# Hand-synchronised macaron block (FFN, windowed attention, FFN): reuse order of the shared projection PSUM bank across attention turns, and the GpSimd normalisation step

A Trainium2 kernel in raw Bass, reviewed for correctness before it was run.

## The reference

~~~python
import numpy as np
import jax
import jax.numpy as jnp
def _softmax(x, axis=-1):
    return jax.nn.softmax(x, axis=axis)
def _gelu(x):
    return jax.nn.gelu(x, approximate=True)
def _silu(x):
    return jax.nn.silu(x)
def _sigmoid(x):
    return jax.nn.sigmoid(x)
def _layernorm(x, axis=-1, eps=1e-05):
    m = jnp.mean(x, axis=axis, keepdims=True)
    v = jnp.var(x, axis=axis, keepdims=True)
    return (x - m) / jnp.sqrt(v + eps)
def _scatter_add(tgt, idx, src, axis=0):
    return tgt.at[idx].add(src)
def _segment_sum(src, seg, n):
    return jax.ops.segment_sum(src, seg, n)
kernel_name = 'mk_macaron_d1_jaxref_r8_bf0d4b'
def setup_inputs(seed: int=0):
    np.random.seed(seed)
    _w = jnp.asarray
    def _L0_attn_setup():
        import jax, jax.numpy as jnp
        import numpy as np
        DIM = 128
        HEADS = 16
        HEAD_DIM = 64
        WINDOW = 64
        key = jax.random.key(seed)
        ks = jax.random.split(key, 9)
        s = lambda fan_in: 1.0 / np.sqrt(fan_in)
        x = jax.random.normal(ks[0], (2, 256, DIM), dtype=jnp.float32)
        W1 = jax.random.uniform(ks[1], (DIM, DIM), jnp.float32, -s(DIM), s(DIM))
        b1 = jax.random.uniform(ks[2], (DIM,), jnp.float32, -s(DIM), s(DIM))
        W2 = jax.random.uniform(ks[3], (DIM, DIM), jnp.float32, -s(DIM), s(DIM))
        b2 = jax.random.uniform(ks[4], (DIM,), jnp.float32, -s(DIM), s(DIM))
        Wg = jax.random.uniform(ks[5], (3 * HEADS * HEAD_DIM, DIM), jnp.float32, -s(DIM), s(DIM))
        bg = jax.random.uniform(ks[6], (3 * HEADS * HEAD_DIM,), jnp.float32, -s(DIM), s(DIM))
        Wo = jax.random.uniform(ks[7], (DIM, HEADS * HEAD_DIM), jnp.float32, -s(HEADS * HEAD_DIM), s(HEADS * HEAD_DIM))
        bo = jax.random.uniform(ks[8], (DIM,), jnp.float32, -s(HEADS * HEAD_DIM), s(HEADS * HEAD_DIM))
        return {'x': x, 'W1': W1, 'b1': b1, 'W2': W2, 'b2': b2, 'Wg': Wg, 'bg': bg, 'Wo': Wo, 'bo': bo}
    _L0_attn_in = _L0_attn_setup()
    def _L0_ffn_setup():
        import jax, jax.numpy as jnp
        import numpy as np
        DIM = 128
        HIDDEN = 384
        SCALE = 1.0 / 127.0
        def _dequant(w_int, dtype):
            return w_int.astype(dtype) * jnp.asarray(SCALE, dtype)
        key = jax.random.key(seed)
        k_x, k_g, k_u, k_d = jax.random.split(key, 4)
        x = jax.random.normal(k_x, (4, 256, DIM), dtype=jnp.float32)
        w_gate = jax.random.randint(k_g, (HIDDEN, DIM), -127, 128, dtype=jnp.int32)
        w_up = jax.random.randint(k_u, (HIDDEN, DIM), -127, 128, dtype=jnp.int32)
        w_down = jax.random.randint(k_d, (DIM, HIDDEN), -127, 128, dtype=jnp.int32)
        return {'x': x, 'w_gate': w_gate, 'w_up': w_up, 'w_down': w_down}
    _L0_ffn_in = _L0_ffn_setup()
    _d = {'L0_attn_x': _L0_attn_in['x'], 'L0_attn_W1': _L0_attn_in['W1'], 'L0_attn_b1': _L0_attn_in['b1'], 'L0_attn_W2': _L0_attn_in['W2'], 'L0_attn_b2': _L0_attn_in['b2'], 'L0_attn_Wg': _L0_attn_in['Wg'], 'L0_attn_bg': _L0_attn_in['bg'], 'L0_attn_Wo': _L0_attn_in['Wo'], 'L0_attn_bo': _L0_attn_in['bo'], 'L0_ffn_w_gate': _L0_ffn_in['w_gate'], 'L0_ffn_w_up': _L0_ffn_in['w_up'], 'L0_ffn_w_down': _L0_ffn_in['w_down']}
    _x0 = _d['L0_attn_x']
    _d['L0_attn_x'] = jax.random.normal(jax.random.fold_in(jax.random.key(seed), 1), (4, 1024, 128), dtype=_x0.dtype)
    del _x0
    return _d
def reference(L0_attn_x, L0_attn_W1, L0_attn_b1, L0_attn_W2, L0_attn_b2, L0_attn_Wg, L0_attn_bg, L0_attn_Wo, L0_attn_bo, L0_ffn_w_gate, L0_ffn_w_up, L0_ffn_w_down):
    def _L0_attn_ref(x, W1, b1, W2, b2, Wg, bg, Wo, bo):
        import jax, jax.numpy as jnp
        import numpy as np
        DIM = 128
        HEADS = 16
        HEAD_DIM = 64
        WINDOW = 64
        b, n, _ = x.shape
        h = jax.nn.silu(x @ W1.T + b1) @ W2.T + b2
        qkv = h @ Wg.T + bg
        q, k, v = jnp.split(qkv, 3, axis=-1)
        reshape = lambda t: t.reshape(b, n, HEADS, HEAD_DIM).transpose(0, 2, 1, 3)
        q, k, v = (reshape(q), reshape(k), reshape(v))
        dots = jnp.einsum('bhid,bhjd->bhij', q, k) * HEAD_DIM ** (-0.5)
        i = jnp.arange(n)[:, None]
        j = jnp.arange(n)[None, :]
        mask = j >= i + WINDOW
        dots = jnp.where(mask, -jnp.inf, dots)
        attn = jax.nn.softmax(dots, axis=-1)
        out = jnp.einsum('bhij,bhjd->bhid', attn, v)
        out = out.transpose(0, 2, 1, 3).reshape(b, n, HEADS * HEAD_DIM)
        return out @ Wo.T + bo
    def _L0_ffn_ref(x, w_gate, w_up, w_down):
        import jax, jax.numpy as jnp
        import numpy as np
        DIM = 128
        HIDDEN = 384
        SCALE = 1.0 / 127.0
        def _dequant(w_int, dtype):
            return w_int.astype(dtype) * jnp.asarray(SCALE, dtype)
        wg = _dequant(w_gate, x.dtype)
        wu = _dequant(w_up, x.dtype)
        wd = _dequant(w_down, x.dtype)
        gate = jnp.einsum('bsd,hd->bsh', x, wg)
        up = jnp.einsum('bsd,hd->bsh', x, wu)
        h = jax.nn.silu(gate) * up
        return jnp.einsum('bsh,dh->bsd', h, wd)
    x = L0_attn_x
    x = x + 0.5 * _L0_ffn_ref(_layernorm(x, axis=-1), L0_ffn_w_gate, L0_ffn_w_up, L0_ffn_w_down)
    x = x + _L0_attn_ref(_layernorm(x, axis=-1), L0_attn_W1, L0_attn_b1, L0_attn_W2, L0_attn_b2, L0_attn_Wg, L0_attn_bg, L0_attn_Wo, L0_attn_bo)
    x = x + 0.5 * _L0_ffn_ref(_layernorm(x, axis=-1), L0_ffn_w_gate, L0_ffn_w_up, L0_ffn_w_down)
    return x
_drawn_inputs = setup_inputs
def setup_inputs(seed=0):
    import zlib
    import numpy as np
    out = dict(_drawn_inputs(seed))
    spreads = {}
    factors = {'L0_attn_W1': 8.0,
     'L0_attn_b1': 8.0,
     'L0_attn_W2': 8.0,
     'L0_attn_b2': 8.0,
     'L0_attn_Wg': 8.0,
     'L0_attn_bg': 8.0,
     'L0_attn_Wo': 8.0,
     'L0_attn_bo': 8.0}
    for name, (base, spread) in spreads.items():
        noise = np.random.default_rng([zlib.crc32(name.encode()), seed]).standard_normal(out[name].shape)
        drawn = base * np.exp(spread * noise) if base else spread * noise
        out[name] = jnp.asarray(drawn.astype(out[name].dtype))
    for name, factor in factors.items():
        out[name] = (out[name] * factor).astype(out[name].dtype)
    return out
~~~

## The kernel before

This version failed with a data race:

~~~text
PsumBankConflict: PSUM bank conflict (core 0): Activation READ(banks) and the earlier PE WRITE(banks) both use PSUM bank 7, partitions 0-31, and nothing orders them: the earlier instruction is PE instruction #303 and engine Activation is only synchronized with PE instructions through #298. Two engines may not access one 2048-byte PSUM bank within the same 32-partition quadrant at the same time, reads included and whether or not their bytes overlap (here partitions 0-127 on PE and 0-127 on Activation): the bank is one single-ported RAM per partition and the hardware does not arbitrate. On trn2 the NEFF runs to completion and NRT reports TRAINIUM_NC_ERROR_TYPE_PSUM_COLLISION (NRT_EXEC_COMPLETED_WITH_ERR, code 1004), a colliding read can return corrupted data and a colliding Activation or DVE write is mostly dropped; measured for every pairing of a PE write, an Activation read or write and a DVE read or write in one block, clean across quadrants and across banks. Order the two with a semaphore wait, or put them on different banks. (neuron-cc's scheduler fences such pairs, in a pass concourse does not run; Tile serializes the accesses to each PSUM bank.)
Prior Instruction I-2554 :  PE Matmult wait:S[wo_added]>=3 out=[dt.float32@banks_set+3584:[[4096, 128], [1, 512]]] in=[dt.float32@hslot1_set:[[1024, 128], [1, 512]], dt.float32@wslot1_set:[[384, 128], [1, 128]]] start_tensor_calc=True stop_tensor_calc=True tile_size=(128, 128) tile_position=(0, 0)  update:S[proj]++1
[cut]
~~~

~~~python
from contextlib import ExitStack
import concourse.bass as bass
from concourse import mybir
F32 = mybir.dt.float32
F32R = mybir.dt.float32r
BF16 = mybir.dt.bfloat16
I32 = mybir.dt.int32
ALU = mybir.AluOpType
ACT = mybir.ActivationFunctionType
AX = mybir.AxisListType
P = 128
BANK = 512
MASKED = -3.0e38
EPS = 1e-5
class Tally:
    def __init__(self, sem, events, step=1):
        self.sem, self.events, self.step = sem, list(events), step
        self.per_pass = len(self.events) * step
    def after(self, event, turn):
        return (turn + 1) * self.per_pass + (self.events.index(event) + 1) * self.step
    def before(self, event, turn):
        return turn * self.per_pass + (self.events.index(event) + 1) * self.step
def macaron(nc, x, w1t, b1, w2t, b2, wqkvt, bqk, bv, wot, bo, wgatet, wupt, wdownt, out):
    TOK, D = x.shape
    BATCH, N = 4, TOK // 4
    DH, WINDOW = 64, 64
    PAIRS = wot.shape[0] // P
    TURNS = BATCH * PAIRS
    HID = wgatet.shape[1]
    HB = HID // P
    FS = 1.0 / 127.0
    CH = 512
    CHUNKS = TOK // CH
    CT = CH // P
    assert D == P and N == 1024 and CH == BANK
    STEPS = N // P
    width = [min(c * P + P + WINDOW, N) for c in range(STEPS)]
    blocks = [-(-w // P) for w in width]
    groups = [-(-2 * n // 4) for n in blocks]
    T_LAG, PV_LAG = 2, 3
    HEADS = "AB"
    SCORE = (0, 2)
    TRANSPOSED = (4, 5)
    ATTEND = 6
    MISC = 7
    JOBS = {0: ["k0"], 1: ["o2", "q0"], 2: ["k1"], 3: ["o3", "q1"], 4: ["v0"], 5: ["o0"], 6: ["v1"], 7: ["o1"]}
    JOB_ORDER = [(c, job) for c in range(STEPS) for job in JOBS[c]]
    T_BANK = {"ln1": 1, "ln2": 7}
    DOWN = 0
    WORK = 7
    def mask_pieces(c):
        lo, hi = c * P + WINDOW, width[c]
        cuts = [lo] + [b for b in (BANK,) if lo < b < hi] + [hi]
        return [(a // BANK, a % BANK, a - lo, b - a) for a, b in zip(cuts, cuts[1:])]
    with ExitStack() as ctx:
        def sb(name, shape, dt=F32):
            return ctx.enter_context(nc.sbuf_tensor(name, shape, dt))
        def sem(name):
            return ctx.enter_context(nc.semaphore(name))
        ident = sb("ident", [P, P])
        ident16 = sb("ident16", [P, P], BF16)
        mask16 = sb("mask16", [P, P], BF16)
        w1_sb = sb("w1_sb", [P, P])
        w2_sb = sb("w2_sb", [P, P])
        b1_sb = sb("b1_sb", [P, 1])
        b2_sb = sb("b2_sb", [P, 1])
        bqk_sb = sb("bqk_sb", [P, PAIRS, 2])
        bv_sb = sb("bv_sb", [P, PAIRS])
        bo_row = sb("bo_row", [1, P])
        ones_row = sb("ones_row", [1, P])
        bo_all = sb("bo_all", [P, P])
        wo_sb = sb("wo_sb", [P, PAIRS, P])
        wff = sb("wff", [P, 2 * HB, P], F32R)
        wdn = sb("wdn", [P, HB, P])
        xres = sb("xres", [P, TOK // P * D])
        h_sb = sb("h_sb", [P, TOK])
        probs = {(c, h): sb(f"probs{c}{h}", [P, blocks[c] * P]) for c in range(STEPS) for h in range(2)}
        probst = [sb(f"probst{k}", [P, 2 * STEPS, P]) for k in range(2)]
        negmax = sb("negmax", [P, STEPS, 2])
        sums = sb("sums", [P, STEPS, 2])
        recips = sb("recips", [P, STEPS, 2])
        qt = [sb(f"qt{r}", [P, N]) for r in range(2)]
        kt = [sb(f"kt{r}", [P, N]) for r in range(2)]
        vs = [sb(f"vs{r}", [P, STEPS, P]) for r in range(2)]
        attn = sb("attn", [P, STEPS, P])
        hslot = [sb(f"hslot{r}", [P, N]) for r in range(2)]
        wslot = [sb(f"wslot{r}", [P, 3, P]) for r in range(2)]
        bslot = [sb(f"bslot{r}", [P, 2]) for r in range(2)]
        LNS = ["ln1", "ln2"]
        xn = {ln: sb(f"xn_{ln}", [P, CT, D]) for ln in LNS}
        stats = {ln: sb(f"stats_{ln}", [P, CT, 6]) for ln in LNS}
        mv = {ln: sb(f"mv_{ln}", [P, CT, 2]) for ln in LNS}
        rstd = {ln: sb(f"rstd_{ln}", [P, CT]) for ln in LNS}
        veps = {ln: sb(f"veps_{ln}", [P, CT]) for ln in LNS}
        mhalf = sb("mhalf", [P, CT])
        xth = sb("xth", [P, 2, CH], F32R)
        gated = sb("gated", [P, HB, CH])
        hidden = sb("hidden", [P, HB, CH])
        x2t = sb("x2t", [P, CH])
        y1 = sb("y1", [P, CH])
        iload = sb("iload", [P, 3 * HID], I32)
        bvx = probst[0][:, 0:PAIRS, :]
        banks = ctx.enter_context(nc.psum_tensor("banks", [P, 8, BANK], F32))
        ints_loaded = sem("ints_loaded")
        x_loaded = sem("x_loaded")
        loaded = sem("loaded")
        consts = sem("consts")
        weights_ready = sem("weights_ready")
        gp_const = sem("gp_const")
        zeroed = sem("zeroed")
        bq_scaled = sem("bq_scaled")
        bvx_ready = sem("bvx_ready")
        bo_done = sem("bo_done")
        stored = sem("stored")
        idle = sem("idle")
        class Phase:
            pass
        def phase(name, lns):
            t = Phase()
            T = lambda n, ev, step=1: Tally(sem(f"{name}_{n}"), ev, step)
            t.stat = {ln: T(f"stat_{ln}", [f"{s}{k}" for s in "sa" for k in range(CT)]) for ln in lns}
            t.rstd = {ln: T(f"rstd_{ln}", ["e", "r"]) for ln in lns}
            t.norm = {ln: T(f"norm_{ln}", ["n"]) for ln in lns}
            t.tr = {ln: T(f"tr_{ln}", ["t"]) for ln in lns}
            t.copied = {ln: T(f"copied_{ln}", ["c"]) for ln in lns}
            t.xlo = T("xlo", ["l"])
            t.gu = T("gu", [f"g{j}" for j in range(HB)] + [f"u{j}" for j in range(HB)])
            t.silu = T("silu", [f"g{j}" for j in range(HB)])
            t.hid = T("hid", [f"h{j}" for j in range(HB)])
            t.down = T("down", ["d"])
            t.x1 = T("x1", ["x"])
            t.biased = T("biased", ["b"])
            t.m1 = T("m1", ["m"])
            t.y1 = T("y1", ["y"])
            t.m2 = T("m2", ["m"])
            t.h = T("h", ["h"])
            return t
        pa, pd = phase("a", LNS), phase("d", LNS[:1])
        T = lambda n, ev, step=1: Tally(sem(n), ev, step)
        by_head = [f"{c}{h}" for c in range(STEPS) for h in HEADS]
        scored = T("scored", by_head)
        maxed = T("maxed", by_head)
        exped = T("exped", by_head)
        inverted = T("inverted", range(STEPS))
        normed = T("normed", by_head)
        turned = T("turned", [(c, g) for c in range(STEPS) for g in range(groups[c])])
        taken = [T("taken_vector", [(c, g) for c in range(STEPS) for g in range(0, groups[c], 2)]),
                 T("taken_scalar", [(c, g) for c in range(STEPS) for g in range(1, groups[c], 2)])]
        attended = T("attended", range(STEPS))
        attn_out = T("attn_out", range(STEPS))
        proj = T("proj", ["k0", "q0", "k1", "q1", "v0", "v1"])
        qk_done = T("qk_done", ["k0", "q0", "k1", "q1"])
        v_done = T("v_done", ["v0", "v1"])
        wo_done = T("wo_done", ["o0", "o1", "o2", "o3"])
        wo_added = T("wo_added", ["o0", "o1", "o2", "o3"])
        slots = T("slots", ["h", "w", "b"], 16)
        credits = {
            "sync": [slots],
            "vector": [maxed, inverted, taken[0], v_done, wo_added],
            "scalar": [exped, taken[1], attn_out, qk_done],
            "tensor": [scored, turned, attended, proj, wo_done],
            "gpsimd": [normed],
        }
        for t in (pa, pd):
            credits["vector"] += [*t.stat.values(), *t.norm.values(), t.xlo, t.hid, t.x1]
            credits["gpsimd"] += [*t.rstd.values(), t.biased]
            credits["tensor"] += [*t.tr.values(), t.gu, t.down, t.m1, t.m2]
            credits["scalar"] += [*t.copied.values(), t.silu, t.y1, t.h]
        def give_credits(eng, name):
            for t in credits[name]:
                eng.sem_inc(t.sem, t.per_pass)
        def half(h):
            return slice(DH * h, DH * h + DH)
        def back(i, c, lag):
            return (i, c - lag) if c >= lag else (i - 1, c - lag + STEPS)
        def job_turn(job, c, i):
            return i + 1 if job[0] in "kqv" else i - 1 if job in ("o2", "o3") else i
        block = ctx.enter_context(nc.Block())
        @block.sync
        def _(sp):
            give_credits(sp, "sync")
            for dst, src in ((iload[:, 0:HID], wgatet), (iload[:, HID:2 * HID], wupt),
                             (iload[:, 2 * HID:3 * HID].rearrange("p (j n) -> p j n", j=HB), wdownt.rearrange("(j p) n -> p j n", p=P))):
                sp.dma_start(dst, src).then_inc(ints_loaded, 16)
            x_src = x.rearrange("(k p) d -> p k d", p=P)
            resident = xres[:].rearrange("p (k d) -> p k d", d=D)
            half_tiles = TOK // P // 2
            for k in range(2):
                tiles = slice(k * half_tiles, (k + 1) * half_tiles)
                sp.dma_start(resident[:, tiles, :], x_src[:, tiles, :]).then_inc(x_loaded, 16)
            for dst, src in (
                (w1_sb[:], w1t), (w2_sb[:], w2t), (b1_sb[:], b1), (b2_sb[:], b2),
                (bqk_sb[:], bqk.rearrange("p (g t) -> p g t", t=2)), (bv_sb[:], bv),
                (wo_sb[:], wot.rearrange("(g p) n -> p g n", p=P)), (bo_row[:], bo),
            ):
                sp.dma_start(dst, src).then_inc(loaded, 16)
            w_src = wqkvt.rearrange("p (t g n) -> p t g n", t=3, n=P)
            def load_slots(n, r):
                h_at = sp.snap((n // PAIRS) * N) if not isinstance(n, int) else 0
                g_at = sp.snap(n % PAIRS) if not isinstance(n, int) else n
                if not isinstance(n, int):
                    sp.wait_ge(proj.sem, proj.after("v1", n - 2))
                    sp.wait_ge(qk_done.sem, qk_done.after("q1", n - 2))
                if not (isinstance(n, int) and n == 0):
                    sp.wait_ge(slots.sem, slots.after("b", n - 1))
                sp.dma_start(hslot[r][:], h_sb[:, bass.ds(h_at, N)]).then_inc(slots.sem, 16)
                sp.dma_start(wslot[r][:].unsqueeze(2), w_src[:, :, bass.ds(g_at, 1), :]).then_inc(slots.sem, 16)
                sp.dma_start(bslot[r][:].unsqueeze(1), bqk_sb[:, bass.ds(g_at, 1), :]).then_inc(slots.sem, 16)
            sp.wait_ge(bq_scaled, 1)
            sp.wait_ge(pa.h.sem, pa.h.after("h", N // CH - 1))
            load_slots(0, 0)
            load_slots(1, 1)
            sp.wait_ge(pa.h.sem, pa.h.after("h", CHUNKS - 1))
            with sp.Fori(0, TURNS // 2 - 1) as i:
                load_slots(i * 2 + 2, 0)
                load_slots(i * 2 + 3, 1)
            out_dst = out.rearrange("(k p) d -> p k d", p=P)
            with sp.Fori(0, CHUNKS) as t:
                at = sp.snap(t * CT)
                sp.wait_ge(pd.x1.sem, pd.x1.after("x", t))
                sp.dma_start(out_dst[:, bass.ds(at, CT), :], resident[:, bass.ds(at, CT), :]).then_inc(stored, 16)
            sp.wait_ge(stored, 16 * CHUNKS)
        @block.gpsimd
        def _(pool):
            give_credits(pool, "gpsimd")
            nc.gpsimd.memset(ident[:], 0.0).then_inc(gp_const, 1)
            nc.gpsimd.memset(mask16[:], 0.0).then_inc(gp_const, 1)
            nc.gpsimd.memset(mhalf[:], -0.5).then_inc(gp_const, 1)
            pool.wait_ge(gp_const, 3)
            nc.gpsimd.affine_select(out=ident[:], in_=ident[:], compare_op=ALU.not_equal, fill=1.0, base=0,
                                    pattern=[[-1, P]], channel_multiplier=1).then_inc(gp_const, 1)
            nc.gpsimd.affine_select(out=mask16[:], in_=mask16[:], compare_op=ALU.is_ge, fill=MASKED, base=-1,
                                    pattern=[[-1, P]], channel_multiplier=1).then_inc(gp_const, 1)
            pool.wait_ge(gp_const, 5)
            nc.gpsimd.tensor_copy(ident16[:], ident[:]).then_inc(gp_const, 1)
            pool.wait_ge(gp_const, 6)
            def rstd_of(t, ln, turn):
                pool.wait_ge(t.stat[ln].sem, t.stat[ln].after(f"a{CT - 1}", turn))
                pool.sem_inc(idle, 1)
                nc.gpsimd.tensor_scalar(veps[ln][:], mv[ln][:, :, 1], EPS, None, ALU.add).then_inc(t.rstd[ln].sem, 1)
                pool.wait_ge(t.rstd[ln].sem, t.rstd[ln].after("e", turn))
                nc.gpsimd.tensor_tensor(rstd[ln][:], veps[ln][:], mhalf[:], ALU.pow).then_inc(t.rstd[ln].sem, 1)
            def add_bias(turn, at):
                pool.wait_ge(pa.norm["ln2"].sem, pa.norm["ln2"].after("n", turn))
                here = xres[:, bass.ds(at, CT * D)].rearrange("p (k d) -> p k d", d=D)
                nc.gpsimd.tensor_tensor(here, here, bo_all[:].unsqueeze(1).to_broadcast([P, CT, P]), ALU.add).then_inc(pa.biased.sem, 1)
            rstd_of(pa, "ln1", 0)
            rstd_of(pa, "ln1", 1)
            for c in range(STEPS):
                if width[c] < blocks[c] * P:
                    for h in range(2):
                        nc.gpsimd.memset(probs[c, h][:, width[c]:], 0.0).then_inc(zeroed, 1)
            pool.wait_ge(bo_done, 2)
            with pool.Fori(1, CHUNKS - 1) as t:
                at = pool.snap((t - 1) * CH)
                rstd_of(pa, "ln2", t - 1)
                rstd_of(pa, "ln1", t + 1)
                add_bias(t - 1, at)
            for t in range(CHUNKS - 2, CHUNKS):
                rstd_of(pa, "ln2", t)
                add_bias(t, t * CH)
            def normalise(c, i):
                pool.wait_ge(inverted.sem, inverted.after(c, i))
                for h in range(2):
                    here = probs[c, h][:, 0:width[c]]
                    nc.gpsimd.tensor_scalar(here, here, recips[:, c, h:h + 1], None, ALU.mult).then_inc(normed.sem, 1)
            with pool.Fori(0, TURNS) as i:
                for c in range(STEPS):
                    normalise(c, i)
            rstd_of(pd, "ln1", 0)
            with pool.Fori(1, CHUNKS) as t:
                rstd_of(pd, "ln1", t)
        @block.scalar
        def _(act):
            give_credits(act, "scalar")
            def copy_transposed(t, ln, turn):
                act.wait_ge(t.tr[ln].sem, t.tr[ln].after("t", turn))
                if ln == "ln1":
                    act.wait_ge(t.gu.sem, t.gu.before(f"u{HB - 1}", turn))
                    nc.scalar.activation(xth[:, 0, :], banks[:, T_BANK[ln], :], ACT.Copy).then_inc(t.copied[ln].sem, 1)
                else:
                    act.wait_ge(t.m1.sem, t.m1.before("m", turn))
                    nc.scalar.activation(x2t[:], banks[:, T_BANK[ln], :], ACT.Copy).then_inc(t.copied[ln].sem, 1)
            def silus(t, turn):
                for j in range(HB):
                    act.wait_ge(t.gu.sem, t.gu.after(f"g{j}", turn))
                    act.wait_ge(t.hid.sem, t.hid.before(f"h{j}", turn))
                    nc.scalar.activation(gated[:, j, :], banks[:, 1 + j, :], ACT.Silu, scale=FS).then_inc(t.silu.sem, 1)
            def mlp(turn, at):
                act.wait_ge(pa.m1.sem, pa.m1.after("m", turn))
                nc.scalar.activation(y1[:], banks[:, T_BANK["ln2"], :], ACT.Silu, bias=b1_sb[:]).then_inc(pa.y1.sem, 1)
                act.wait_ge(pa.m2.sem, pa.m2.after("m", turn))
                nc.scalar.activation(h_sb[:, bass.ds(at, CH)], banks[:, T_BANK["ln2"], :], ACT.Identity, bias=b2_sb[:]).then_inc(pa.h.sem, 1)
            copy_transposed(pa, "ln1", 0)
            silus(pa, 0)
            copy_transposed(pa, "ln1", 1)
            act.wait_ge(bo_done, 1)
            nc.scalar.activation(bo_all[:], banks[:, WORK, 0:P], ACT.Copy).then_inc(bo_done, 1)
            with act.Fori(1, CHUNKS - 1) as t:
                at_last = act.snap((t - 1) * CH)
                silus(pa, t)
                copy_transposed(pa, "ln2", t - 1)
                copy_transposed(pa, "ln1", t + 1)
                mlp(t - 1, at_last)
            silus(pa, CHUNKS - 1)
            for t in range(CHUNKS - 2, CHUNKS):
                copy_transposed(pa, "ln2", t)
                mlp(t, t * CH)
            def queries_keys(name, n, r):
                kind, j = name[0], int(name[1])
                act.wait_ge(proj.sem, proj.after(name, n))
                dst = (qt if kind == "q" else kt)[r][:, j * BANK:(j + 1) * BANK]
                if kind == "q":
                    done = nc.scalar.activation(dst, banks[:, MISC, :], ACT.Identity, bias=bslot[r][:, 0:1], scale=DH ** -0.5)
                else:
                    done = nc.scalar.activation(dst, banks[:, MISC, :], ACT.Identity, bias=bslot[r][:, 1:2])
                done.then_inc(qk_done.sem, 1)
            def exps(c, i):
                act.wait_ge(turned.sem, turned.after((c, groups[c] - 1), i - 1))
                for h in range(2):
                    act.wait_ge(maxed.sem, maxed.after(f"{c}{HEADS[h]}", i))
                    src = banks[:, SCORE[h]:SCORE[h] + 2, :].rearrange("p b n -> p (b n)")[:, 0:width[c]]
                    nc.scalar.activation(probs[c, h][:, 0:width[c]], src, ACT.Exp, bias=negmax[:, c, h:h + 1],
                                         accum_out=sums[:, c, h:h + 1]).then_inc(exped.sem, 1)
            def take(c, g, i):
                act.wait_ge(turned.sem, turned.after((c, g), i))
                act.wait_ge(attended.sem, attended.after(*reversed(back(i, c, 2))))
                w = min(4, 2 * blocks[c] - 4 * g)
                nc.scalar.activation(probst[c % 2][:, 4 * g:4 * g + w, :].rearrange("p t q -> p (t q)"),
                                     banks[:, TRANSPOSED[g % 2], 0:w * P], ACT.Copy).then_inc(taken[1].sem, 1)
            def attention_out(c, i):
                act.wait_ge(attended.sem, attended.after(c, i))
                act.wait_ge(wo_done.sem, wo_done.after(f"o{c // 2}", i - 1))
                nc.scalar.activation(attn[:, c, :], banks[:, ATTEND, 0:P], ACT.Copy).then_inc(attn_out.sem, 1)
            def step(c, i, r, carry=True, here=True, more=True):
                ti, tc = back(i, c, T_LAG)
                ai, ac = back(i, c, PV_LAG)
                turning = c < STEPS + T_LAG and (carry or c >= T_LAG)
                if turning and groups[tc] > 1:
                    take(tc, 1, ti)
                if here:
                    exps(c, i)
                if carry or c >= PV_LAG:
                    attention_out(ac, ai)
                if turning and groups[tc] > 3:
                    take(tc, 3, ti)
                if more:
                    for job in JOBS[c]:
                        if job[0] in "kq":
                            queries_keys(job, i + 1, 1 - r)
            for name in qk_done.events:
                queries_keys(name, 0, 0)
            for c in range(STEPS):
                step(c, 0, 0, carry=False)
            with act.Fori(0, TURNS // 2 - 1) as i2:
                for c in range(STEPS):
                    step(c, i2 * 2 + 1, 1)
                for c in range(STEPS):
                    step(c, i2 * 2 + 2, 0)
            for c in range(STEPS):
                step(c, TURNS - 1, 1, more=False)
            for c in range(PV_LAG):
                tail_step = c
                ti, tc = back(TURNS, c, T_LAG)
                ai, ac = back(TURNS, c, PV_LAG)
                if c < T_LAG:
                    take(tc, 1, ti)
                attention_out(ac, ai)
                if c < T_LAG:
                    take(tc, 3, ti)
            copy_transposed(pd, "ln1", 0)
            with act.Fori(0, CHUNKS - 1) as t:
                silus(pd, t)
                copy_transposed(pd, "ln1", t + 1)
            silus(pd, CHUNKS - 1)
        @block.vector
        def _(dve):
            give_credits(dve, "vector")
            nc.vector.memset(ones_row[:], 1.0).then_inc(consts, 1)
            nc.vector.memset(bvx, 1.0).then_inc(consts, 1)
            dve.wait_ge(consts, 2)
            dve.wait_ge(ints_loaded, 16 * 3)
            nc.vector.tensor_copy(wff[:], iload[:, 0:2 * HID].rearrange("p (j n) -> p j n", n=P)).then_inc(weights_ready, 1)
            nc.vector.tensor_copy(wdn[:], iload[:, 2 * HID:3 * HID].rearrange("p (j n) -> p j n", n=P)).then_inc(weights_ready, 1)
            def statistics(t, ln, turn, at):
                dve.wait_ge(t.rstd[ln].sem, t.rstd[ln].before("r", turn))
                if ln == "ln2":
                    dve.wait_ge(t.x1.sem, t.x1.after("x", turn))
                for k in range(CT):
                    nc.vector.bn_stats(stats[ln][:, k, :], xres[:, bass.ds(at + k * D, D)]).then_inc(t.stat[ln].sem, 1)
                dve.wait_ge(t.stat[ln].sem, t.stat[ln].after(f"s{CT - 1}", turn))
                dve.sem_inc(idle, 1)
                for k in range(CT):
                    nc.vector.bn_aggr(mv[ln][:, k, :], stats[ln][:, k, :]).then_inc(t.stat[ln].sem, 1)
            def layernorm(t, ln, turn, at):
                dve.wait_ge(t.tr[ln].sem, t.tr[ln].before("t", turn))
                dve.wait_ge(t.rstd[ln].sem, t.rstd[ln].after("r", turn))
                for k in range(CT):
                    last = nc.vector.tensor_scalar(xn[ln][:, k, :], xres[:, bass.ds(at + k * D, D)], mv[ln][:, k, 0:1],
                                                   rstd[ln][:, k:k + 1], ALU.subtract, ALU.mult)
                last.then_inc(t.norm[ln].sem, 1)
            def low(t, turn):
                dve.wait_ge(t.copied["ln1"].sem, t.copied["ln1"].after("c", turn))
                nc.vector.tensor_tensor(xth[:, 1, :], banks[:, T_BANK["ln1"], :], xth[:, 0, :], ALU.subtract).then_inc(t.xlo.sem, 1)
            def gate(t, turn):
                for j in range(HB):
                    dve.wait_ge(t.silu.sem, t.silu.after(f"g{j}", turn))
                    dve.wait_ge(t.gu.sem, t.gu.after(f"u{j}", turn))
                    dve.wait_ge(t.down.sem, t.down.before("d", turn))
                    nc.vector.tensor_tensor(hidden[:, j, :], gated[:, j, :], banks[:, 1 + HB + j, :], ALU.mult).then_inc(t.hid.sem, 1)
            def residual(t, turn, at):
                dve.wait_ge(t.down.sem, t.down.after("d", turn))
                here = xres[:, bass.ds(at, CT * D)]
                nc.vector.scalar_tensor_tensor(out=here, in0=banks[:, DOWN, :], scalar=0.5 * FS * FS, in1=here,
                                               op0=ALU.mult, op1=ALU.add).then_inc(t.x1.sem, 1)
            dve.wait_ge(x_loaded, 16 * 2)
            statistics(pa, "ln1", 0, 0)
            layernorm(pa, "ln1", 0, 0)
            statistics(pa, "ln1", 1, CH)
            low(pa, 0)
            layernorm(pa, "ln1", 1, CH)
            dve.wait_ge(loaded, 16 * 8)
            for g in range(PAIRS):
                nc.vector.tensor_scalar(bvx[:, g, :], bvx[:, g, :], bv_sb[:, g:g + 1], None, ALU.mult).then_inc(bvx_ready, 1)
            nc.vector.tensor_scalar(bqk_sb[:, :, 0], bqk_sb[:, :, 0], DH ** -0.5, None, ALU.mult).then_inc(bq_scaled, 1)
            gate(pa, 0)
            low(pa, 1)
            residual(pa, 0, 0)
            with dve.Fori(1, CHUNKS - 1) as t:
                at_last, at, at_next = dve.snap((t - 1) * CH), dve.snap(t * CH), dve.snap((t + 1) * CH)
                statistics(pa, "ln2", t - 1, at_last)
                statistics(pa, "ln1", t + 1, at_next)
                layernorm(pa, "ln2", t - 1, at_last)
                layernorm(pa, "ln1", t + 1, at_next)
                gate(pa, t)
                low(pa, t + 1)
                residual(pa, t, at)
            t = CHUNKS - 1
            statistics(pa, "ln2", t - 1, (t - 1) * CH)
            layernorm(pa, "ln2", t - 1, (t - 1) * CH)
            gate(pa, t)
            residual(pa, t, t * CH)
            statistics(pa, "ln2", t, t * CH)
            layernorm(pa, "ln2", t, t * CH)
            dve.wait_ge(pa.biased.sem, pa.biased.after("b", CHUNKS - 1))
            def row_max(c, i):
                for h in range(2):
                    dve.wait_ge(scored.sem, scored.after(f"{c}{HEADS[h]}", i))
                    src = banks[:, SCORE[h]:SCORE[h] + 2, :].rearrange("p b n -> p (b n)")[:, 0:width[c]]
                    nc.vector.tensor_reduce(negmax[:, c, h:h + 1], src, AX.X, ALU.max, negate=True).then_inc(maxed.sem, 1)
            def invert(c, i):
                dve.wait_ge(exped.sem, exped.after(f"{c}B", i))
                nc.vector.reciprocal(recips[:, c, :], sums[:, c, :]).then_inc(inverted.sem, 1)
            def take(c, g, i):
                dve.wait_ge(turned.sem, turned.after((c, g), i))
                dve.wait_ge(attended.sem, attended.after(*reversed(back(i, c, 2))))
                w = min(4, 2 * blocks[c] - 4 * g)
                nc.vector.tensor_copy(probst[c % 2][:, 4 * g:4 * g + w, :].rearrange("p t q -> p (t q)"),
                                      banks[:, TRANSPOSED[g % 2], 0:w * P]).then_inc(taken[0].sem, 1)
            def values(name, n, r):
                j = int(name[1])
                dve.wait_ge(proj.sem, proj.after(name, n))
                nc.vector.tensor_copy(vs[r][:, 4 * j:4 * j + 4, :].rearrange("p m d -> p (m d)"), banks[:, MISC, :]).then_inc(v_done.sem, 1)
            def add_output(name, i):
                j = int(name[1])
                at = (i // PAIRS) * N + j * 2 * P
                at = at if isinstance(at, int) else dve.snap(at)
                dve.wait_ge(wo_done.sem, wo_done.after(name, i))
                dve.wait_ge(wo_added.sem, wo_added.after(name, i - 1))
                here = xres[:, bass.ds(at, 2 * P)]
                nc.vector.tensor_tensor(here, banks[:, MISC, 0:2 * P], here, ALU.add).then_inc(wo_added.sem, 1)
            def step(c, i, r, carry=True, more=True):
                ti, tc = back(i, c, T_LAG)
                turning = carry or c >= T_LAG
                row_max(c, i)
                if turning:
                    take(tc, 0, ti)
                for job in JOBS[c]:
                    if job[0] == "o" and (carry or job in ("o0", "o1")):
                        add_output(job, job_turn(job, c, i))
                if turning and groups[tc] > 2:
                    take(tc, 2, ti)
                invert(c, i)
                for job in JOBS[c]:
                    if job[0] == "v" and more:
                        values(job, i + 1, 1 - r)
            values("v0", 0, 0)
            values("v1", 0, 0)
            for c in range(STEPS):
                step(c, 0, 0, carry=False)
            with dve.Fori(0, TURNS // 2 - 1) as i2:
                for c in range(STEPS):
                    step(c, i2 * 2 + 1, 1)
                for c in range(STEPS):
                    step(c, i2 * 2 + 2, 0)
            for c in range(STEPS):
                step(c, TURNS - 1, 1, more=False)
            for c in range(T_LAG):
                ti, tc = back(TURNS, c, T_LAG)
                take(tc, 0, ti)
                take(tc, 2, ti)
            add_output("o2", TURNS - 1)
            add_output("o3", TURNS - 1)
            dve.wait_ge(wo_added.sem, wo_added.after("o3", TURNS - 1))
            statistics(pd, "ln1", 0, 0)
            layernorm(pd, "ln1", 0, 0)
            low(pd, 0)
            with dve.Fori(0, CHUNKS - 1) as t:
                at, at_next = dve.snap(t * CH), dve.snap((t + 1) * CH)
                statistics(pd, "ln1", t + 1, at_next)
                layernorm(pd, "ln1", t + 1, at_next)
                gate(pd, t)
                low(pd, t + 1)
                residual(pd, t, at)
            gate(pd, CHUNKS - 1)
            residual(pd, CHUNKS - 1, (CHUNKS - 1) * CH)
        @block.tensor
        def _(pe):
            give_credits(pe, "tensor")
            mm = nc.tensor.matmul
            def transposed(t, ln, turn):
                pe.wait_ge(t.norm[ln].sem, t.norm[ln].after("n", turn))
                for k in range(CT):
                    last = nc.tensor.transpose(banks[:, T_BANK[ln], k * P:(k + 1) * P], xn[ln][:, k, :], ident[:])
                last.then_inc(t.tr[ln].sem, 1)
            def gate_up(t, turn):
                pe.wait_ge(t.xlo.sem, t.xlo.after("l", turn))
                for j in range(2 * HB):
                    if j < HB:
                        pe.wait_ge(t.silu.sem, t.silu.before(f"g{j}", turn))
                    else:
                        pe.wait_ge(t.hid.sem, t.hid.before(f"h{j - HB}", turn))
                    mm(banks[:, 1 + j, :], wff[:, j, :], xth[:, 0, :], start=True, stop=False)
                    mm(banks[:, 1 + j, :], wff[:, j, :], xth[:, 1, :], start=False, stop=True).then_inc(t.gu.sem, 1)
            def down(t, turn):
                pe.wait_ge(t.hid.sem, t.hid.after(f"h{HB - 1}", turn))
                pe.wait_ge(t.x1.sem, t.x1.before("x", turn))
                for k in range(CT):
                    for j in range(HB):
                        last = mm(banks[:, DOWN, k * P:(k + 1) * P], hidden[:, j, k * P:(k + 1) * P], wdn[:, j, :],
                                  start=(j == 0), stop=(j == HB - 1))
                last.then_inc(t.down.sem, 1)
            def mlp1(turn):
                pe.wait_ge(pa.copied["ln2"].sem, pa.copied["ln2"].after("c", turn))
                mm(banks[:, T_BANK["ln2"], :], w1_sb[:], x2t[:], start=True, stop=True).then_inc(pa.m1.sem, 1)
            def mlp2(turn):
                pe.wait_ge(pa.y1.sem, pa.y1.after("y", turn))
                mm(banks[:, T_BANK["ln2"], :], w2_sb[:], y1[:], start=True, stop=True).then_inc(pa.m2.sem, 1)
            pe.wait_ge(gp_const, 6)
            transposed(pa, "ln1", 0)
            pe.wait_ge(weights_ready, 2)
            gate_up(pa, 0)
            pe.wait_ge(pa.silu.sem, pa.silu.after("g0", 0))
            transposed(pa, "ln1", 1)
            pe.wait_ge(loaded, 16 * 8)
            pe.wait_ge(consts, 2)
            pe.wait_ge(bvx_ready, PAIRS)
            for g in range(PAIRS):
                mm(banks[:, WORK, 0:P], bvx[:, g, :], wo_sb[:, g, :], start=(g == 0), stop=False)
            mm(banks[:, WORK, 0:P], ones_row[:], bo_row[:], start=False, stop=True).then_inc(bo_done, 1)
            down(pa, 0)
            pe.wait_ge(bo_done, 2)
            with pe.Fori(1, CHUNKS - 1) as t:
                gate_up(pa, t)
                pe.wait_ge(pa.h.sem, pa.h.before("h", t - 1))
                transposed(pa, "ln2", t - 1)
                mlp1(t - 1)
                pe.wait_ge(pa.silu.sem, pa.silu.after("g0", t))
                transposed(pa, "ln1", t + 1)
                down(pa, t)
                mlp2(t - 1)
            t = CHUNKS - 1
            gate_up(pa, t)
            pe.wait_ge(pa.h.sem, pa.h.before("h", t - 1))
            transposed(pa, "ln2", t - 1)
            mlp1(t - 1)
            down(pa, t)
            mlp2(t - 1)
            pe.wait_ge(pa.h.sem, pa.h.before("h", t))
            transposed(pa, "ln2", t)
            mlp1(t)
            mlp2(t)
            def misc_read(job, n):
                if job[0] in "kq":
                    pe.wait_ge(qk_done.sem, qk_done.after(job, n))
                elif job[0] == "v":
                    pe.wait_ge(v_done.sem, v_done.after(job, n))
                else:
                    pe.wait_ge(wo_added.sem, wo_added.after(job, n))
            def project(name, n, r):
                kind, j = name[0], int(name[1])
                if name == "k0":
                    pe.wait_ge(slots.sem, slots.after("b", n))
                w = wslot[r][:, "qkv".index(kind), :]
                bank = banks[:, MISC, :]
                if kind != "v":
                    last = mm(bank, w, hslot[r][:, j * BANK:(j + 1) * BANK], start=True, stop=True)
                else:
                    for m in range(4):
                        toks = slice((4 * j + m) * P, (4 * j + m + 1) * P)
                        last = mm(bank[:, m * P:(m + 1) * P], hslot[r][:, toks], w, start=True, stop=True)
                last.then_inc(proj.sem, 1)
            def output(name, i):
                j = int(name[1])
                g_at = (i % PAIRS) * P
                g_at = g_at if isinstance(g_at, int) else pe.snap(g_at)
                pe.wait_ge(attn_out.sem, attn_out.after(2 * j + 1, i))
                w = wo_sb[:].rearrange("p g n -> p (g n)")[:, bass.ds(g_at, P)]
                for b in range(2):
                    last = mm(banks[:, MISC, b * P:(b + 1) * P], attn[:, 2 * j + b, :], w, start=True, stop=True)
                last.then_inc(wo_done.sem, 1)
            def masks(c, i):
                pe.wait_ge(exped.sem, exped.after(*(lambda t, s: (f"{s}B", t))(*back(i, c, 1))))
                for h in range(2):
                    for b, col, m0, w in mask_pieces(c):
                        mm(banks[:, SCORE[h] + b, col:col + w], ident16[:], mask16[:, m0:m0 + w], start=True, stop=False, skip_group_check=True)
            def score(c, i, r):
                masked = {b for b, _, _, _ in mask_pieces(c)}
                if c == 0:
                    pe.wait_ge(qk_done.sem, qk_done.after("q1", i))
                edges = list(range(0, width[c], BANK)) + [width[c]]
                for b, (a, z) in enumerate(zip(edges, edges[1:])):
                    for h in range(2):
                        last = mm(banks[:, SCORE[h] + b, 0:z - a], qt[r][half(h), c * P:(c + 1) * P], kt[r][half(h), a:z],
                                  start=b not in masked, stop=True, skip_group_check=True)
                        if z == width[c]:
                            last.then_inc(scored.sem, 1)
            def turn(c, g, i):
                pe.wait_ge(normed.sem, normed.after(f"{c}B", i))
                if g >= 2:
                    pe.wait_ge(taken[g % 2].sem, taken[g % 2].after((c, g - 2), i))
                else:
                    n, s = back(i, c, 1)
                    if groups[s] <= g % 2:
                        n, s = back(i, c, 2)
                    k = max(k for k in range(groups[s]) if k % 2 == g % 2)
                    pe.wait_ge(taken[g % 2].sem, taken[g % 2].after((s, k), n))
                for t in range(4 * g, min(4 * g + 4, 2 * blocks[c])):
                    kb, h = t // 2, t % 2
                    last = nc.tensor.transpose(banks[:, TRANSPOSED[g % 2], (t - 4 * g) * P:(t - 4 * g + 1) * P],
                                               probs[c, h][:, kb * P:(kb + 1) * P], ident[:])
                last.then_inc(turned.sem, 1)
            def attend(c, i, r):
                if c == 0:
                    pe.wait_ge(v_done.sem, v_done.after("v1", i))
                n, s = back(i, c, 1)
                pe.wait_ge(attn_out.sem, attn_out.after(s, n))
                for e in range(2):
                    last = max((k for k in range(groups[c]) if k % 2 == e), default=None)
                    if last is not None:
                        pe.wait_ge(taken[e].sem, taken[e].after((c, last), i))
                for kb in range(blocks[c]):
                    for h in range(2):
                        last = mm(banks[half(h), ATTEND, 0:P], vs[r][:, kb, half(h)], probst[c % 2][:, 2 * kb + h, :],
                                  start=(kb == 0), stop=(kb == blocks[c] - 1), skip_group_check=True)
                last.then_inc(attended.sem, 1)
            def turns_of(c, i, gs):
                for g in gs:
                    if g < groups[c]:
                        turn(c, g, i)
            def step(c, i, r, carry=True, more=True, final=False):
                ti, tc = back(i, c, T_LAG)
                ai, ac = back(i, c, PV_LAG)
                turning, attending = carry or c >= T_LAG, carry or c >= PV_LAG
                def do(job):
                    n = job_turn(job, c, i)
                    if job[0] in "kqv":
                        if not more:
                            return
                    elif not carry and job in ("o2", "o3"):
                        return
                    k = JOB_ORDER.index((c, job))
                    before_c, before = JOB_ORDER[k - 1]
                    misc_read(before, job_turn(before, before_c, i if k else i - 1)) if more or before[0] == "o" else None
                    if job[0] in "kqv":
                        project(job, n, 1 - r)
                    else:
                        output(job, n)
                score(c, i, r)
                if turning:
                    turns_of(tc, ti, (0, 1))
                for job in JOBS[c]:
                    if job[0] == "o":
                        do(job)
                if attending:
                    attend(ac, ai, r if c >= PV_LAG else 1 - r)
                if turning:
                    turns_of(tc, ti, (2, 3))
                for job in JOBS[c]:
                    if job[0] != "o":
                        do(job)
                if not (final and c == STEPS - 1):
                    n, s = (i, c + 1) if c + 1 < STEPS else (i + 1, 0)
                    masks(s, n)
            pe.wait_ge(pa.h.sem, pa.h.after("h", CHUNKS - 1))
            pe.wait_ge(pa.x1.sem, pa.x1.after("x", CHUNKS - 1))
            pe.wait_ge(zeroed, 2 * sum(width[c] < blocks[c] * P for c in range(STEPS)))
            last = None
            for name in proj.events:
                if last:
                    misc_read(last, 0)
                project(name, 0, 0)
                last = name
            misc_read(last, 0)
            masks(0, 0)
            for c in range(STEPS):
                step(c, 0, 0, carry=False)
            with pe.Fori(0, TURNS // 2 - 1) as i2:
                for c in range(STEPS):
                    step(c, i2 * 2 + 1, 1)
                for c in range(STEPS):
                    step(c, i2 * 2 + 2, 0)
            for c in range(STEPS):
                step(c, TURNS - 1, 1, more=False, final=True)
            for c in range(PV_LAG):
                ti, tc = back(TURNS, c, T_LAG)
                ai, ac = back(TURNS, c, PV_LAG)
                if c < T_LAG:
                    turns_of(tc, ti, (0, 1))
                attend(ac, ai, 1)
                if c < T_LAG:
                    turns_of(tc, ti, (2, 3))
            misc_read("o1", TURNS - 1)
            output("o2", TURNS - 1)
            misc_read("o2", TURNS - 1)
            output("o3", TURNS - 1)
            pe.wait_ge(wo_added.sem, wo_added.after("o3", TURNS - 1))
            transposed(pd, "ln1", 0)
            with pe.Fori(0, CHUNKS - 1) as t:
                gate_up(pd, t)
                pe.wait_ge(pd.silu.sem, pd.silu.after("g0", t))
                transposed(pd, "ln1", t + 1)
                down(pd, t)
            gate_up(pd, CHUNKS - 1)
            down(pd, CHUNKS - 1)
def kernel(L0_attn_x, L0_attn_W1, L0_attn_b1, L0_attn_W2, L0_attn_b2, L0_attn_Wg, L0_attn_bg, L0_attn_Wo, L0_attn_bo,
           L0_ffn_w_gate, L0_ffn_w_up, L0_ffn_w_down):
    import numpy as np
    import concourse.bacc as bacc
    from concourse.bass_utils import run_bass_kernel_spmd
    x = np.asarray(L0_attn_x)
    bg = np.asarray(L0_attn_bg).reshape(3, -1, P)
    arrays = {
        "x": x.reshape(-1, x.shape[-1]),
        "w1t": np.asarray(L0_attn_W1).T, "b1": np.asarray(L0_attn_b1).reshape(-1, 1),
        "w2t": np.asarray(L0_attn_W2).T, "b2": np.asarray(L0_attn_b2).reshape(-1, 1),
        "wqkvt": np.asarray(L0_attn_Wg).T,
        "bqk": bg[0:2].transpose(2, 1, 0).reshape(P, -1), "bv": bg[2].T,
        "wot": np.asarray(L0_attn_Wo).T, "bo": np.asarray(L0_attn_bo).reshape(1, -1),
        "wgatet": np.asarray(L0_ffn_w_gate).T, "wupt": np.asarray(L0_ffn_w_up).T, "wdownt": np.asarray(L0_ffn_w_down).T,
    }
    nc = bacc.Bacc("TRN2", target_bir_lowering=False, num_devices=1)
    feed, args = {}, []
    for name, a in arrays.items():
        feed[f"in_{name}"] = np.ascontiguousarray(a)
        args.append(nc.dram_tensor(f"in_{name}", a.shape, mybir.dt.from_np(a.dtype), kind="ExternalInput").ap())
    out = nc.dram_tensor("y", arrays["x"].shape, F32, kind="ExternalOutput").ap()
    macaron(nc, *args, out)
    r = run_bass_kernel_spmd(nc, [feed], core_ids=[0])
    return r.results[0]["y"].reshape(x.shape)
~~~

## The change

The attention phase runs 32 turns (4 batches × 8 head pairs) as a software pipeline. One PSUM bank, MISC, is shared by the Q/K/V projections of the next turn and by the output projections of the current and previous turns. The change makes each job on that bank wait for the reader of the last job that really ran before it, so the first turn (no o2/o3) and the last turn (no k/q/v) are chained like the steady ones. The GpSimd normalisation also gets a small semaphore bump between its wait and its two multiplies, as the layernorm helpers already have.

~~~diff
--- before.py
+++ after.py
@@ -260,8 +260,9 @@
                 rstd_of(pa, "ln2", t)
                 add_bias(t, t * CH)
             def normalise(c, i):
                 pool.wait_ge(inverted.sem, inverted.after(c, i))
+                pool.sem_inc(idle, 1)
                 for h in range(2):
                     here = probs[c, h][:, 0:width[c]]
                     nc.gpsimd.tensor_scalar(here, here, recips[:, c, h:h + 1], None, ALU.mult).then_inc(normed.sem, 1)
             with pool.Fori(0, TURNS) as i:
@@ -661,18 +662,18 @@
             def step(c, i, r, carry=True, more=True, final=False):
                 ti, tc = back(i, c, T_LAG)
                 ai, ac = back(i, c, PV_LAG)
                 turning, attending = carry or c >= T_LAG, carry or c >= PV_LAG
+                def runs(job):
+                    return more if job[0] in "kqv" else carry or job in ("o0", "o1")
                 def do(job):
-                    n = job_turn(job, c, i)
-                    if job[0] in "kqv":
-                        if not more:
-                            return
-                    elif not carry and job in ("o2", "o3"):
+                    if not runs(job):
                         return
                     k = JOB_ORDER.index((c, job))
-                    before_c, before = JOB_ORDER[k - 1]
-                    misc_read(before, job_turn(before, before_c, i if k else i - 1)) if more or before[0] == "o" else None
+                    earlier = [(s, name, i) for s, name in JOB_ORDER[:k] if runs(name)]
+                    s, name, t = earlier[-1] if earlier else (*JOB_ORDER[-1], i - 1)
+                    misc_read(name, job_turn(name, s, t))
+                    n = job_turn(job, c, i)
                     if job[0] in "kqv":
                         project(job, n, 1 - r)
                     else:
                         output(job, n)
~~~

## The check

The check is the build for the chip, then a run in the instruction-level simulator with its race detector on. The run must end, and the outputs must be finite and agree with the reference within bounds. The ways it can end:

A. it passes
B. a data race: two accesses to the same memory (SBUF, PSUM or DRAM) that nothing orders, a PSUM bank conflict among them
C. a semaphore race: a wait that different increments can meet, or an increment or clear that is not ordered with a wait and can change what the wait sees
D. deadlock or hang: instructions wait on each other for ever, whether the build finds the cycle, the simulator stops, or the run times out
E. NaN or inf turns up in an output or on the way
F. wrong values: finite, but they differ from the reference by more than the check allows
G. a read of memory that was never written or still holds another tile's data, or an access out of bounds
H. the build refuses the kernel: no space, an operand or instruction that the hardware rules do not allow, or a check of the builder such as low-precision accumulation
I. the chip stops the program with an error

## The review, before the run

**MISC, bank 7 (the changed place).** PE writes it; ACT reads k/q; DVE reads v/o. `do` now filters `JOB_ORDER[:k]` by `runs(name)`.
- Turn 0 (`carry=False`): k0 falls back to `o1` at turn −1. That wait is `wo_added >= 2`, met by the 4 credits. The real predecessor, the prologue's v1, is covered by `misc_read(last, 0)`.
- q0 now waits `qk_done.after("k0", 1)`. The old code waited for the skipped o2 (`wo_added >= 3`, credits only), which is the reported conflict.
- The rest of turn 0 chains k1←q0, q1←k1, v0←q1, o0←v0, v1←o0, o1←v1, with turns taken from `job_turn`.
- Turns 1–30: all ten jobs run, so each waits on its neighbour, and k0 waits on o1 of turn i−1.
- Turn 31 (`more=False`): o2 waits on o1 of turn 30, then o3←o2, o0←o3, o1←o0. The tail waits on o1 and then o2 explicitly.

**Deadlock from the new waits.** Each awaited read sits earlier in its engine's program.
- k0's ACT read ends step 0, and q0 comes in step 1.
- v0's DVE read ends step 4, and o0 comes in step 5.
- In steps 1 and 3, DVE's `add_output` precedes any `take(tc, 2)`, and PE's q job follows the source of each. No cycle found.

**Score banks 0–3.** `masks` waits for `exped` B of the previous step, and ACT waits for `maxed`, so DVE, ACT and PE are serial per bank. The mask's `start=True` clears the bank's bits; the score then uses `start=False`, adding on mask columns and overwriting the others. At c=3 the mask splits 448–511 / 0–63, and each piece starts its own bank.

**Transpose banks 4 and 5.** `groups` is 1,2,2,3,3,4,4,4. The case c=1, g=1 has no odd group at c=0 and correctly goes back to (7,3) of the previous turn. DVE reads only bank 4, ACT only bank 5.

**Bank 6.** `attend` waits `attn_out` of the previous step. The two heads write disjoint quadrants, so their interleaved groups do not clear each other.

**SBUF reuse.**
- `probst[c % 2]` is protected by `attended` of c−2; parity survives the turn boundary because there are 8 steps.
- `probs` rewrites wait `turned(..., i - 1)`. That chain also covers `recips` and `sums`, through `normed` and `inverted`.
- `attn` waits `wo_done` of turn i−1.
- `qt/kt/vs[1-r]` are rewritten after `proj`, which follows every PE read of turn i−1.
- `hslot/wslot/bslot` wait `proj` v1 and `qk_done` q1 of n−2. `slots` reaches a full count before the next three loads.

**Counts.** `taken_vector` has 13 events per turn and `taken_scalar` 10, matching the takes and the two tail steps. `zeroed` is 14 on both sides. Each waited tally has one producing engine or queue. `idle` gains 256 increments, is never waited on, and was already incremented by both engines.

**Uninitialised reads.** Probability padding is zeroed and awaited; every PSUM range read was written in full.

**Phase D.** Bank 1 is free because PE waited `normed(7B, 31)`, which implies the last exp. Banks 4–6 are covered by `taken` and `attn_out`. Its pipeline is phase A's without ln2. Phase A had already run before the reported conflict: PE #303 is exactly turn 0's q0 by dynamic count.

**Numerics.** −3e38 fits bf16 and stays finite after adding a score. The row max always includes an unmasked column. Attention is fp32, and the FFN uses a high/low split against exact integer weights. The factors of 8 make logits run to thousands, so near ties amplify small upstream errors.

**Least trust.** Everything beyond step 1 of turn 0 has no shown execution: the 64-column `attend` tiles, the tail, and precision under large logits. The ordering argument closes each place by a line.

A 0.74, B 0.08, C 0.02, D 0.04, E 0.02, F 0.07, G 0.01, H 0.01, I 0.01

Forecast: A.

## The result

The version passed the check. It also gave the right result on a Trainium2 chip.

## Why

**The earlier failure can be located exactly.** The reported write carries `wait:S[wo_added]>=3` and reads `hslot1_set`. In the old `do`, q0 of turn 0 took `o2` as its predecessor. Its wait was `wo_added.after("o2", -1)` = 0·4 + 3 = 3, already met by the 4 credits.

Counting PE matmuls and transposes agrees with the message:
- Phase A has 32 + 32 transposes, 96 gate/up, 96 down, 16 MLP and 9 bias matmuls: 281.
- The projection prologue has 4 + 8, giving 293.
- `masks(0, 0)` adds 2, and `score(0)` adds 2, giving 297.
- k0 is therefore #298. Two masks and two scores later, q0 is #303.

Activation was ordered only through #298, which is k0. So ACT's read of k0 in bank 7 had nothing between it and q0's write.

**What the change alters.** Only six waits differ.
- In turn 0, q0 now follows k0 through `qk_done.after("k0", 1)` = 2·4 + 1 = 9: four credits, four prologue reads, then this read. q1 likewise follows k1, with a wait of 11. Before, q1 waited for the skipped o3, again met by credits.
- In turn 31 the old expression gave `None` for all four outputs, because each listed predecessor was a skipped k, q or v. They now wait for 126, 127, 128 and 129 on `wo_added`. The tail continues with 130 and 131, and the last wait is 132.

Turn 31 was probably ordered indirectly already. The turns that precede each output wait for `normed`, which follows DVE's `invert`, and that follows the earlier `add_output` in DVE's program. The old code was not run that far.

Turn 0 had no such cover. Step 1 does no turning. In step 3 the waits reach ACT's `exps(2)`, which stands before ACT's read of k1.

**Why the new waits do not hang.** In code order, ACT's read of k0 ends its step 0 and needs no PE work later than k0. PE's q0 stands in step 1. The same holds for k1 in step 2 and q1 in step 3. Had the filter picked a job that stands later in PE's program, PE would wait for a read of data it had not yet produced.

**Score banks.** `masks` waits for `exped` of head B of the previous step, and ACT's exp waits for `maxed`. The mask's `start=True` clears the bank's bits, and `start=b not in masked` lets the score add onto the mask. A `start=True` on a masked bank would discard the mask.

**Other reuse.** Banks 4 and 5 are split by `g % 2` between DVE and ACT. For c=1, g=1 there is no odd group at c=0, and `back(i, c, 2)` finds the right earlier group. `attend` waits `attn_out` of the previous step before writing bank 6 again.

**Numerics.** The run shows that the values agree within the bounds for the inputs used. It does not show the margin.

**Not settled.** The added `pool.sem_inc(idle, 1)` runs 32·8 = 256 times and nothing waits on `idle`. No version without it was run with the new waits, so its effect is unknown. Nor was a version run with only the two turn-0 waits.

## On a chip

The Trainium skill ("ScalarE: Activation LUTs") measures `exp` off by up to 165 ULP. The `has_written` bits inherited from earlier work, which "PSUM — Partial Sum Buffer" describes, are answered in the code by the leading `start=True` of each matmul group. The chip run shown gave the right result, so neither spoiled that run.

## The review in hindsight

The forecast was right. The deciding step was walking the job chain of MISC through turn 0, the steady turns and turn 31: "q0 now waits `qk_done.after("k0", 1)`. The old code waited for the skipped o2 (`wo_added >= 3`, credits only), which is the reported conflict." It then stated that each awaited read stands earlier in its engine's program, showed this for k0, v0 and the output reads of steps 1 and 3, and found no cycle.

One claim was given without its working: "PE #303 is exactly turn 0's q0 by dynamic count". The count holds (281 + 12 + 2 + 2 makes k0 #298, and five more reach q0), but the review does not print it.

The review also did not single out q1 of turn 0, which had the same hole through o3. Its chain "q1←k1" covers the new wait all the same.

## What to carry to other kernels

When a pipeline skips jobs in its first or last turn, derive each wait from the last job that really ran on the shared buffer, and walk the first, steady and last turns separately. A wait on a skipped job may already be met by starting credits, so compute its number and ask which increment meets it. After adding such a wait, place the awaited read and the waiter in code order, and follow what the read itself waits for on every engine in the chain, to look for a hang. PSUM sharing has to be ordered by bank and quadrant, reads included, as the Trainium skill ("PSUM — Partial Sum Buffer") states.
